# A change to a kernel

A Trainium2 kernel in raw Bass. Each change is traced through the code before it is run; then its result is given, and at the end why.

## The inputs

The reference program's inputs, by name, type and shape:

~~~text
L0_attn_x: float32 [4, 512, 128]
L0_attn_W_state: float32 [128, 128]
L0_attn_b_state: float32 [128]
L0_attn_W_gate: float32 [128, 128]
L0_attn_b_gate: float32 [128]
L0_ffn_ln1_w: float32 [128]
L0_ffn_ln1_b: float32 [128]
L0_ffn_in_proj_w: float32 [384, 128]
L0_ffn_in_proj_b: float32 [384]
L0_ffn_out_proj_w: float32 [128, 128]
L0_ffn_out_proj_b: float32 [128]
L0_ffn_ln2_w: float32 [128]
L0_ffn_ln2_b: float32 [128]
L0_ffn_router_w: float32 [8, 128]
L0_ffn_w1: float32 [8, 128, 256]
L0_ffn_w2: float32 [8, 256, 128]
L1_attn_w_qkv: float32 [128, 3072]
L1_attn_b_qkv: float32 [3072]
L1_attn_w_out: float32 [1024, 128]
L1_attn_b_out: float32 [128]
L1_ffn_Wp1: float32 [128, 128]
L1_ffn_bp1: float32 [128]
L1_ffn_Wp2: float32 [128, 8]
L1_ffn_bp2: float32 [8]
L1_ffn_W1: float32 [8, 128, 256]
L1_ffn_b1: float32 [8, 256]
L1_ffn_W2: float32 [8, 256, 128]
L1_ffn_b2: float32 [8, 128]
L1_ffn_Wo: float32 [128, 128]
L1_ffn_bo: float32 [128]
~~~

## The kernel

This version passes the check below. Parts that the changes do not touch are left out, as marked.

~~~python
from contextlib import ExitStack
import numpy as np
import concourse.bass as bass
from concourse import mybir
ALU = mybir.AluOpType
ACT = mybir.ActivationFunctionType
F32 = mybir.dt.float32
F32R = mybir.dt.float32r
I32 = mybir.dt.int32
X = mybir.AxisListType.X
P = 128
B, T, D = 4, 512, 128
CH = T // P
BD = B * D
H0, HD0 = 16, 8
E = 8
F = 256
FT = F // P
H1, HD1 = 16, 64
PAIRS = H1 // 2
UNIT = 256
UNITS = B * T // UNIT
TB = P // H1
KB = UNIT // TB
MB = KB // 4
VECTOR_SPREADS = (4, 6)
OB = MB // 2
EPS = 1e-5
NEG = -3.0e38
MASKED = -1.0e30
XNT_STEP = (0, 19, 28, 37)
PX_STEP = (0, 27, 35, 46)
ATT_EXP_STEP = (53, 69, 88, 105)
ATTT_STEP = (98, 120, 143, 168)
H2T_STEP = (134, 151, 174, 194)
ROUTER_EXP_STEP = 204
MOE_STEP = 207
MOE_PERIOD = 9
GATE_TANH_STEP = [MOE_STEP + MOE_PERIOD * c + 1 for c in range(CH)]
MOE_LAG = 20
FREE_US = 0.3
COPY_BANKS = 2
COPIES = ([(kind, c) for c in range(CH) for kind in ("xnT", "px")]
          + [("attT", 0), ("attT", 1), ("h2T", 0), ("attT", 2), ("h2T", 1), ("attT", 3), ("h2T", 2), ("h2T", 3)])
COPY_AT = {use: n for n, use in enumerate(COPIES)}
MISC_BANKS = 4
MISC = ([("bias", 0, 0)] + [("qkv", 0, b) for b in range(B)] + [("qkv", 1, b) for b in range(B)]
# ... lines 48 to 50 left out
MISC_AT = {use: n for n, use in enumerate(MISC)}
def build(nc, ins, out):
    with ExitStack() as ctx:
        def sb(name, *shape, dt=F32):
            return ctx.enter_context(nc.sbuf_tensor(name, list(shape), dt))
        def sem(name):
            return ctx.enter_context(nc.semaphore(name))
        bank = [ctx.enter_context(nc.psum_tensor(f"bank{i}", [P, 512], F32)) for i in range(8)]
        first = ExitStack()
        def first_sb(name, *shape):
            return first.enter_context(nc.sbuf_tensor(name, list(shape), F32))
        w_qkv = first_sb("w_qkv", P, 3, H1 * HD1)
        xnT = first_sb("xnT", P, CH, B, P)
        sc = first_sb("sc", P, CH, B, B, H0)
        w_in = first_sb("w_in", P, 3 * D)
        rows0 = first_sb("rows0", P, 5 * D)
        first.close()
        w_lo = sb("w_lo", P, 3, H1 * HD1, dt=F32R)
        w_hi = sb("w_hi", P, 3, H1 * HD1, dt=F32R)
        xc_hi = sb("xc_hi", P, UNIT, dt=F32R)
        xc_lo = sb("xc_lo", P, UNIT, dt=F32R)
        spare_words = sb("spare_words", P, 512)
        ident = sb("ident", P, P)
        w_state = sb("w_state", P, D)
        w_gate = sb("w_gate", P, D)
        w_op = sb("w_op", P, D)
        w_router = sb("w_router", P, E)
        w1 = sb("w1", P, E * F)
        w2 = sb("w2", P, E, FT, D)
        cols0 = sb("cols0", P, 5)
        bqk = sb("bqk", P, 2, PAIRS)
        bq8 = sb("bq8", P, PAIRS)
        bv_row = sb("bv_row", P, H1 * HD1)
        w_out = sb("w_out", P, PAIRS, D)
# ... lines 85 to 94 left out
        def over(tensor, shape, first=0):
            flat = tensor[:]
            while len(flat.shape) > 2:
                free = "abcd"[:len(flat.shape) - 1]
                flat = flat.rearrange(f"p {' '.join(free)} -> p {' '.join(free[:-2])} ({free[-2]} {free[-1]})")
            names = "abcd"[:len(shape)]
            flat = flat[:, first:first + int(np.prod(shape))]
            return flat.rearrange(f"p ({' '.join(names)}) -> p {' '.join(names)}", **dict(zip(names, shape)))
# ... lines 103 to 150 left out
        d_early = sem("early_weights_loaded")
# ... lines 152 to 156 left out
        consts = sem("constants_ready")
# ... lines 158 to 192 left out
        bc_done = sem("scaled_biases_ready")
        p1_ready = sem("policy_hidden_ready")
        a1_ready = sem("policy_gelu_ready")
        p2_ready = sem("policy_logits_ready")
        sel_ready = sem("expert_chosen")
        f_ready = sem("ffn1_hidden_ready")
        f_gelu = sem("ffn1_gelu_ready")
        r_ready = sem("ffn1_reasoned_ready")
        r_done = sem("ffn1_reasoned_read")
        o_ready = sem("ffn1_out_ready")
        z1_ready = sem("ffn1_sum_ready")
        tz1_ready = sem("ffn1_tanh_ready")
        mix1_ready = sem("ffn1_gate_ready")
        xnb2_ready = sem("xn2_plus_bias_ready")
        qT = over(heads_words, (UNIT, H1), CH * B * 3 * D)
        kT = over(sums_words, (UNIT, H1))
        xc = sb("xc", P, UNIT)
        posb = sb("posb", P, PAIRS, P)
        vt = over(xn_tok, (2, H1 * HD1))
        vb = over(w2, (KB, HD1))
        sc1 = over(heads_words, (KB, H1), CH * B * 3 * D + UNIT * H1)
        m1 = over(heads_words, (3, KB), CH * B * 3 * D + UNIT * H1 + KB * H1)
        pex = over(w1, (4, 4, P)).rearrange("p r k (t g) -> p r k t g", t=TB)
        ptT = over(heads_words, (2, 4, P))
        onT = over(z_tok, (UNIT, PAIRS))
        v_dram = nc.dram_tensor("v_by_token", (2, P, H1 * HD1), F32, kind="Internal").ap()
        S, TR, O, PR = bank[0:2], bank[2:4], [bank[4], bank[7]], bank[5:7]
        FB = [bank[2], bank[3], bank[4], bank[7]]
        HALVES = [slice(0, KB // 2), slice(KB // 2, KB)]
        YB = [bank[0], bank[1], bank[7], bank[4]]
        QB = [bank[5], bank[2], bank[4], bank[5]]
        KB4 = [bank[6], bank[3], bank[7], bank[6]]
        VB = [bank[0], bank[1], bank[6], bank[5]]
        w_split = sem("w_qkv_split")
        halves_ready = sem("unit_split")
        empty_unit = sem("empty_unit_ready")
        masks_in = sem("masks_loaded")
        xc_ready = sem("unit_staged")
        posb_ready = sem("positions_ready")
        q_ready = sem("q_projected")
        q_free = sem("q_copied")
        k_ready = sem("k_projected")
        k_free = sem("k_copied")
        v_ready = sem("v_projected")
        v_free = sem("v_copied")
        v_out = sem("v_stored")
        v_in = sem("v_by_block_loaded")
        vb_free = sem("v_by_block_used")
        v_made = sem("v_of_next_unit_made")
        score = sem("scores_ready")
        sc_max = sem("block_scores_ready")
        sc_sub = sem("unit_scores_centred")
        sc_exp = sem("unit_exp_ready")
        prob = sem("unit_probs_ready")
        small = sem("softmax_step")
        small_split = sem("split_step")
        spread_v = sem("vector_spread_probs")
        spread_p = sem("gpsimd_spread_probs")
        turned = sem("probs_turned")
        tcopy = sem("turned_probs_copied")
        pvd = sem("pv_ready")
        even_copied = sem("values_of_even_blocks_copied")
        odd_copied = sem("values_of_odd_blocks_copied")
        s_ready = sem("attention_output_ready")
        s_free = sem("attention_output_read")
        gated = sem("output_step")
        y_done = sem("tile_output_ready")
        def tile_of(t, n):
            return t[:].rearrange("p c b d -> p (c b) d")[:, bass.ds(n, 1), :].rearrange("p a d -> p (a d)")
        def wait_spread(engine, u, m):
            if m in VECTOR_SPREADS:
                engine.wait_ge(spread_v, len(VECTOR_SPREADS) * u + VECTOR_SPREADS.index(m) + 1)
            else:
                others = [n for n in range(MB) if n not in VECTOR_SPREADS]
                engine.wait_ge(spread_p, len(others) * u + others.index(m) + 1)
        def copy_of(n, half, h):
            src = O[n % 2][half * HD1:(half + 1) * HD1, :].rearrange("p (k t q h) -> p k t q h", k=4, t=TB, h=2)
            dst = onT[h * HD1:(h + 1) * HD1, n * 64:(n + 1) * 64, :].rearrange("p (k j t) q -> p k j (t q)", k=4, j=2)
            return dst[:, :, half, :], src[:, :, :, :, h].rearrange("p k t q -> p k (t q)")
        block = ctx.enter_context(nc.Block())
        def misc_bank(use):
            return bank[3 + MISC_AT[use] % MISC_BANKS]
        def turn_bank(c):
            return bank[7] if c < CH - 1 else bank[1]
        def copy_bank(use):
            return bank[1 + COPY_AT[use] % COPY_BANKS]
        @block.sync
        def _(sp):
            xs = ins["x"].rearrange("b (c p) d -> p c b d", p=P)
            for c in range(CH):
                sp.dma_start(x_tok[:, c], xs[:, c]).then_inc(d_x[c], 16)
                if c == 0:
# ... lines 285 to 287 left out
                    for dst, name in early:
                        sp.dma_start(dst, ins[name]).then_inc(d_early, 16)
            sp.dma_start(w1[:], ins["w1"]).then_inc(d_moe, 16)
            sp.dma_start(w2[:], ins["w2"]).then_inc(d_moe, 16)
# ... lines 292 to 294 left out
            for dst, name in late:
                sp.dma_start(dst, ins[name]).then_inc(d_late, 16)
            sp.wait_ge(hg_ready, FT * CH * E)
            wide = [HD1, UNIT // TB, TB * H1]
# ... lines 299 to 302 left out
            sp.wait_ge(xn2T_done, 1)
            sp.dma_start(xc[:], xn2T[:, 0, :]).then_inc(xc_ready, 16)
            def v_store():
                sp.dma_start(v_dram.rearrange("b p n -> p b n"), vt[:]).then_inc(v_out, 16)
            def v_load():
                sp.dma_start(vb[:], v_dram.rearrange("b (k t) (g d) -> (t g) (b k) d", t=TB, d=HD1)
                             ).then_inc(v_in, 16)
            def y_store(u):
                sp.dma_start(out[bass.ds(u, 1), :, :, :].rearrange("u b p d -> p (u b) d"),
                             s_all[:].rearrange("p c b d -> p (c b) d")[:, bass.ds(2 * u, 2), :]).then_inc(d_out, 16)
# ... lines 313 to 318 left out
            sp.wait_ge(xn2T_done, CH)
            sp.dma_start(xc[:], xn2T[:, 1, :]).then_inc(xc_ready, 16)
            sp.wait_ge(v_free, 4)
            v_store()
            sp.wait_ge(v_out, 16)
            v_load()
            with sp.Fori(0, UNITS - 1) as u:
                sp.wait_ge(v_free, 4 * u + 8)
                sp.sem_inc(v_made, 1)
                sp.wait_ge(v_in, u * 16 + 16)
# ... lines 329 to 342 left out
        N_EARLY, N_MOE, N_LATE = 7 * 16, 2 * 16, 12 * 16
        @block.gpsimd
        def _(gp):
# ... lines 346 to 355 left out
            def own(ins_):
                steps[0] += 1
                ins_.then_inc(pool, 1)
                gp.wait_ge(pool, steps[0])
            def deviation(ln, c):
                gp.wait_ge(var_ready, ln * CH + c + 1)
                nc.gpsimd.tensor_tensor(rstd[:, ln, c, :], var[:, ln, c, :], exps[:], ALU.pow).then_inc(rstd_ready, 1)
            def second_norm(c):
                gp.wait_ge(rstd_ready, c + 1)
                own(nc.gpsimd.tensor_tensor(again[:, c, :], mv[:, 0, c, :, 1], rstd[:, 0, c, :], ALU.mult))
                own(nc.gpsimd.tensor_tensor(again[:, c, :], again[:, c, :], rstd[:, 0, c, :], ALU.mult))
                own(nc.gpsimd.tensor_scalar(again[:, c, :], again[:, c, :], EPS, None, ALU.add))
                nc.gpsimd.tensor_tensor(again[:, c, :], again[:, c, :], exps[:], ALU.pow).then_inc(again_ready, 1)
# ... lines 369 to 378 left out
            def qk_products(c):
                gp.wait_ge(misc_free, MISC_AT[("qkv", c, B - 1)] + 1)
                n = 0
                for s in range(B):
                    q = qkv[:, c, s:s + 1, 0:D].broadcast_to([P, s + 1, D])
                    ins_ = nc.gpsimd.tensor_tensor(prod[:, c, n:n + s + 1, :], q, qkv[:, c, 0:s + 1, D:2 * D], ALU.mult)
                    n += s + 1
                ins_.then_inc(qk_prod, 1)
            def pv_products(c):
                gp.wait_ge(prob_ready, c + 1)
                n = 0
                for s in range(B):
                    for u in range(s + 1):
                        prb = sc[:, c, s, u, :].unsqueeze(2).broadcast_to([P, H0, HD0])
                        dst = att[:, c, 0, :] if s == 0 else prod[:, c, n, :]
                        ins_ = nc.gpsimd.tensor_tensor(
                            dst.rearrange("p (h d) -> p h d", h=H0), prb,
                            qkv[:, c, u, 2 * D:3 * D].rearrange("p (h d) -> p h d", h=H0), ALU.mult)
                        n += 1
                ins_.then_inc(pv_prod, 1)
            def plus_bias(c):
                gp.wait_ge(normed, c + 1)
                nc.gpsimd.tensor_tensor(
                    xnb[:, c], xn_tok[:, c], rows0[:, 3 * D:4 * D].unsqueeze(1).broadcast_to([P, B, D]),
                    ALU.add).then_inc(xnb_ready, 1)
            plus_bias(0)
            plus_bias(1)
# ... lines 406 to 422 left out
            def positions_of(chunk):
                nc.gpsimd.tensor_tensor(posb[:], chunk.broadcast_to([P, PAIRS, P]),
                                        bqk[:, 1, :].unsqueeze(2).broadcast_to([P, PAIRS, P]),
                                        ALU.add).then_inc(posb_ready, 1)
# ... lines 427 to 436 left out
            def spread_pool(u, m):
                gp.wait_ge(turned, u * MB + m + 1)
                nc.gpsimd.tensor_tensor(
                    pex[:, m % 4], sc1[:, 4 * m:4 * m + 4, :].unsqueeze(2).broadcast_to([P, 4, TB, H1]),
                    own_token[:].unsqueeze(1).unsqueeze(3).broadcast_to([P, 4, TB, H1]), ALU.mult).then_inc(spread_p, 1)
            def output(u, b):
                s = tile_of(s_all, 2 * u + b)
                gp.wait_ge(s_free, 2 * u + b + 3)
                nc.gpsimd.tensor_tensor(s, s, tile_of(z1, 2 * u + b), ALU.mult).then_inc(gated, 1)
                gp.wait_ge(gated, 2 * u + b + 1)
                nc.gpsimd.tensor_tensor(s, s, tile_of(x_tok, 2 * u + b), ALU.add).then_inc(y_done, 1)
# ... lines 448 to 467 left out
        def _(pe):
            def fill(use):
                n = MISC_AT[use]
                if n >= MISC_BANKS:
                    pe.wait_ge(misc_free, n - MISC_BANKS + 1)
                return misc_bank(use)
            def turn(dst, src):
                for b in range(B):
                    mm = pe.transpose(dst[:, b * P:(b + 1) * P], src[:, b, :], ident[:])
                return mm
            def fill_copy(use):
                n = COPY_AT[use]
                if n >= COPY_BANKS:
                    pe.wait_ge(copied, n - COPY_BANKS + 1)
                return copy_bank(use)
            def turn_xn(c):
                pe.wait_ge(normed, c + 1)
                turn(fill_copy(("xnT", c)), xn_tok[:, c]).then_inc(copy_ready, 1)
            def proj_px(c):
                dst = fill_copy(("px", c))
                pe.wait_ge(copied, COPY_AT[("xnT", c)] + 1)
                pe.matmul(dst[:], w_state[:], xnT[:, c].rearrange("p b t -> p (b t)"),
                          start=True, stop=True).then_inc(copy_ready, 1)
            def per_token(use, lhs, rhs, n):
                dst = fill(use)
                for b in range(B):
                    mm = pe.matmul(dst[:, b * n:(b + 1) * n], lhs[:, b, :], rhs, start=(b == 0), stop=(b == B - 1),
                                   skip_group_check=True)
                mm.then_inc(misc_ready, 1)
            def heads(c):
                for b in range(B):
                    pe.matmul(fill(("qkv", c, b))[:, 0:3 * D], xnT[:, c, b, :], w_in[:],
                              start=True, stop=True).then_inc(misc_ready, 1)
            def turn_att(c):
                pe.wait_ge(att_ready, c + 1)
                turn(fill_copy(("attT", c)), att[:, c]).then_inc(copy_ready, 1)
            def gate(c):
                per_token(("gate", c, 0), xnT[:, c], w_gate[:], D)
            def proj(c):
                pe.wait_ge(copied, COPY_AT[("attT", c)] + 1)
                per_token(("proj", c, 0), attT[:, c], w_op[:], D)
            def turn_h2(c):
                pe.wait_ge(normed, CH + c + 1)
                turn(fill_copy(("h2T", c)), z_tok[:, c]).then_inc(copy_ready, 1)
            def router(c):
                pe.wait_ge(copied, COPY_AT[("h2T", c)] + 1)
                per_token(("router", c, 0), h2T[:, c], w_router[:], E)
# ... lines 515 to 549 left out
            def hidden(i):
                c, e = divmod(i, E)
                for f in range(FT):
                    n = FT * i + f
                    if n < 4:
                        pe.wait_ge(misc_free, len(MISC))
                        pe.wait_ge(copied, len(COPIES))
                    else:
                        pe.wait_ge(hg_ready, n - 3)
                    pe.matmul(bank[1 + n % 4][:], w1[:, (e * F + f * P):(e * F + (f + 1) * P)],
                              h2T[:, c].rearrange("p b t -> p (b t)"), start=True, stop=True).then_inc(hm_ready, 1)
            def mix_out(i):
                e = i % E
                pe.wait_ge(hg_ready, FT * (i + 1))
                if i >= 2:
                    pe.wait_ge(y_free, i - 1)
                for f in range(FT):
                    for b in range(B):
                        mm = pe.matmul(bank[5 + i % 2][:, b * D:(b + 1) * D],
                                       hg[:, (FT * i + f) % 4, b * P:(b + 1) * P], w2[:, e, f, :],
                                       start=(f == 0 and b == 0), stop=(f == FT - 1), skip_group_check=True)
                mm.then_inc(y_ready, 1)
            def turn_state(c):
                pe.wait_ge(chain_state, (c + 1) * P)
                if c:
                    pe.wait_ge(xn2T_done, c)
                turn(turn_bank(c), state[:, c]).then_inc(sT_ready, 1)
            def turn_xn2(c):
                pe.wait_ge(normed, 2 * CH + c + 1)
                pe.wait_ge(sT_free, c + 1)
                turn(turn_bank(c), xn2_tok[:, c]).then_inc(xn2T_ready, 1)
# ... lines 581 to 590 left out
            turn_xn2(CH - 2)
            def w_parts(part, cols):
                return w_hi[:, part, cols], w_lo[:, part, cols]
            def product(dst, left, right, start, stop):
                pairs = [(left[0], right[0]), (left[0], right[1]), (left[1], right[0])]
                for n, (lhs, rhs) in enumerate(pairs):
                    mm = pe.matmul(dst, lhs, rhs, start=start and n == 0, stop=stop and n == 2, skip_group_check=True)
                return mm
            def project_heads(u, part, quads, whole=False):
                ready = (q_ready, k_ready)[part]
                for quad in quads:
                    if quad == 3:
                        pe.wait_ge((q_free, k_free)[part], 4 * u + 1)
                    elif quad == 2 and not whole:
                        pe.wait_ge(z1_ready, B)
                    elif quad == 0 and not whole:
                        if part == 0:
                            pe.wait_ge(halves_ready, u)
                        pe.wait_ge(s_free, 2 * (u - 1) + part + 1)
                    for j in range(2):
                        col = (2 * quad + j) * P
                        dst = (QB, KB4)[part][quad][:, j * UNIT:(j + 1) * UNIT]
                        if whole:
                            mm = pe.matmul(dst, w_qkv[:, part, col:col + P], xc[:],
                                           start=(j == 0), stop=(j == 1), skip_group_check=True)
                        else:
                            mm = product(dst, w_parts(part, slice(col, col + P)), (xc_hi[:], xc_lo[:]), j == 0, j == 1)
                    mm.then_inc(ready, 1)
            def project_v(u, n, whole=False):
                b, half = divmod(n, 2)
                if n == 2:
                    pe.wait_ge(k_free, 4 * u + 4)
                elif n == 3:
                    pe.wait_ge(q_free, 4 * u + 4)
                elif not whole:
                    pe.wait_ge(z1_ready, B)
                    pe.wait_ge(sc_max, u * MB)
                cols, tokens = slice(half * 512, (half + 1) * 512), slice(b * P, (b + 1) * P)
                if whole:
                    mm = pe.matmul(VB[n][:], xc[:, tokens], w_qkv[:, 2, cols], start=True, stop=True)
                else:
                    mm = product(VB[n][:], (xc_hi[:, tokens], xc_lo[:, tokens]), w_parts(2, cols), True, True)
                mm.then_inc(v_ready, 1)
            def scores(u, m, first=False):
                if not first or m >= 2:
                    pe.wait_ge(sc_max, u * MB + m - 1)
                for i in range(4):
                    cols = slice((4 * m + i) * TB, (4 * m + i + 1) * TB)
                    mm = pe.matmul(S[m % 2][:, i * P:(i + 1) * P], qT[:, cols, :].rearrange("p t h -> p (t h)"),
                                   kT[:, cols, :].rearrange("p t h -> p (t h)"),
                                   start=(i == 0), stop=(i == 3), skip_group_check=True)
                mm.then_inc(score, 1)
            def turn_probs(u, m, last=False):
                wait_spread(pe, u, m)
                if m == 0 and not last:
                    pe.wait_ge(q_free, 4 * u + 6)
                if m == 1 and not last:
                    pe.wait_ge(k_free, 4 * u + 6)
                pe.wait_ge(tcopy, u * MB + m + 1)
                for i in range(4):
                    mm = pe.transpose(TR[m % 2][:, i * P:(i + 1) * P],
                                      pex[:, m % 4, i].rearrange("p t g -> p (t g)"), ident[:])
                mm.then_inc(turned, 1)
            def values(u, last=False):
                for m in range(MB):
# ... lines 656 to 669 left out
                    for i in range(4):
                        half, col = i % 2, 2 * (m % 2) + i // 2
                        mm = pe.matmul(O[m // 2 % 2][half * HD1:(half + 1) * HD1, col * P:(col + 1) * P],
                                       vb[:, 4 * m + i, :], ptT[:, m % 2, i], start=(col == 0), stop=(col == 3),
                                       skip_group_check=True)
                    mm.then_inc(pvd, 1)
                    if not last and m in (1, 3):
                        project_v(u + 1, 2 + m // 2)
            def attention_out(u, b, last=False):
                pe.wait_ge(even_copied, u * OB + 2 * b + 4)
                pe.wait_ge(odd_copied, u * OB + 2 * b + 4)
                if last:
                    pe.wait_ge(s_free, 2 * u + b + 1)
                else:
                    pe.wait_ge(v_free, 4 * u + 8 - b)
                for p in range(PAIRS):
                    mm = pe.matmul(PR[b][:, 0:D], onT[:, b * P:(b + 1) * P, p], w_out[:, p, :],
                                   start=(p == 0), stop=(p == PAIRS - 1))
                mm.then_inc(s_ready, 1)
            pe.wait_ge(d_late, N_LATE)
            pe.wait_ge(y_free, CH * E)
# ... lines 691 to 701 left out
            xn2T_cb = xn2T[:, 0:UNITS, :].rearrange("p u t -> p (u t)").rearrange("p (c b t) -> p c b t", c=CH, b=B)
            pe.matmul(bank[2][:, 0:B], w_p1[:], xn2T_cb[:, CH - 1, :, P - 1], start=True, stop=True).then_inc(p1_ready, 1)
            project_v(0, 0, whole=True)
            project_v(0, 1, whole=True)
            pe.wait_ge(a1_ready, 1)
            pe.wait_ge(k_free, 2)
            for b in range(B):
                mm = pe.matmul(bank[3][0:1, b * E:(b + 1) * E], a1[:, b:b + 1], w_p2[:],
                               start=(b == 0), stop=(b == B - 1), skip_group_check=True)
            mm.then_inc(p2_ready, 1)
            project_v(0, 2, whole=True)
            project_v(0, 3, whole=True)
            pe.wait_ge(masks_in, 32)
            pe.wait_ge(q_free, 4)
            pe.wait_ge(v_free, 2)
            for m in range(MB):
                scores(0, m, first=True)
# ... lines 719 to 727 left out
            for b in range(B):
# ... lines 729 to 731 left out
                else:
                    pe.wait_ge(v_free, 4)
                for f in range(FT):
                    mm = pe.matmul(bank[5 + b % 2][:], ew[:, b, F + f * D:F + (f + 1) * D], hg1[:, b, f, :],
                                   start=(f == 0), stop=(f == FT - 1))
                mm.then_inc(r_ready, 1)
            pe.wait_ge(sc_max, MB)
            for b in range(B):
                pe.wait_ge(r_done, b + 1)
                for t in range(CH):
                    mm = pe.matmul(YB[b][:, t * D:(t + 1) * D], rT[:, b, t * P:(t + 1) * P], w_o[:],
                                   start=(t == 0), stop=(t == CH - 1), skip_group_check=True)
                mm.then_inc(o_ready, 1)
            pe.wait_ge(halved, 2)
            pe.wait_ge(w_split, 6)
# ... lines 747 to 758 left out
                turn_probs(u, 1)
                values(u)
                for m in range(MB):
                    scores(u + 1, m)
                    if m == MB // 2 - 1:
                        attention_out(u, 1)
            turn_probs(UNITS - 1, 0, last=True)
            turn_probs(UNITS - 1, 1, last=True)
            values(UNITS - 1, last=True)
            attention_out(UNITS - 1, 1, last=True)
        @block.scalar
        def _(act):
            def halves(t):
                return t.rearrange("p b t -> p (b t)")
            def copy_half(use, h, dst, bias=None, scale=1.0):
                c = use[1]
                if h == 0:
                    act.wait_ge(copy_ready, COPY_AT[use] + 1)
                cols = slice(h * 256, (h + 1) * 256)
                o, i = halves(dst[:, c])[:, cols], copy_bank(use)[:, cols]
                ins_ = (nc.scalar.copy(o, i) if bias is None else
                        nc.scalar.activation(o, i, ACT.Identity, bias=bias, scale=scale))
                if h:
                    ins_.then_inc(copied, 1)
            def side(t):
                for c in range(CH):
                    for h in range(2):
                        if c and t == XNT_STEP[c] + h:
                            copy_half(("xnT", c), h, xnT)
                        if c and t == PX_STEP[c] + h:
                            copy_half(("px", c), h, px, cols0[:, 0:1])
                        if t == ATTT_STEP[c] + h:
# ... lines 791 to 831 left out
            for t in range(T):
                act.wait_ge(chain_sum, t + 1)
                nc.scalar.activation(state[:, t // P, :, t % P], bank[0][:, 0:B], ACT.Tanh).then_inc(chain_state, 1)
                side(t)
            for t in range(T, MOE_STEP + MOE_PERIOD * E * CH + MOE_LAG + 3):
                side(t)
            def q_copy(u, quads, pairs=(0, 1)):
                for quad in quads:
                    act.wait_ge(q_ready, 4 * u + quad + 1)
                    for j in pairs:
                        for h in range(2):
                            pair = 2 * quad + j
                            rows = slice(h * HD1, (h + 1) * HD1)
                            q = nc.scalar.activation(qT[0:HD1, :, 2 * pair + h], QB[quad][rows, j * UNIT:(j + 1) * UNIT],
                                                     ACT.Identity, bias=bq8[rows, pair:pair + 1],
                                                     scale=float(HD1) ** -0.5)
                    if pairs[-1] == 1:
                        q.then_inc(q_free, 1)
            def exponential(u, h):
                act.wait_ge(sc_sub, 2 * u + h + 1)
                nc.scalar.activation(sc1[:, HALVES[h]], sc1[:, HALVES[h]], ACT.Exp).then_inc(sc_exp, 1)
            def even_copy(u, n):
                act.wait_ge(pvd, u * MB + 2 * n + 4)
                if n % 2 == 0:
                    act.wait_ge(s_ready, 2 * u + n // 2 + 1)
                for h in range(2):
                    dst, src = copy_of(n, 0, h)
                    o = nc.scalar.copy(dst, src)
                o.then_inc(even_copied, 1)
            def values(u, last=False):
                for m in range(MB):
                    if m in (1, 2) and not last:
                        q_copy(u + 1, (3,), (m - 1,))
                    act.wait_ge(turned, u * MB + m + 5)
                    act.wait_ge(pvd, u * MB + m + 1)
                    nc.scalar.copy(ptT[:, m % 2].rearrange("p k c -> p (k c)"), TR[m % 2][:]).then_inc(tcopy, 1)
                    if m >= 2 and m % 2 == 0:
                        even_copy(u, m // 2 - 1)
                even_copy(u, OB - 1)
            act.wait_ge(bc_done, 2)
            q_copy(0, range(4))
            act.wait_ge(p1_ready, 1)
            nc.scalar.activation(a1[:], bank[2][:, 0:B], ACT.Gelu, bias=b_p1[:]).then_inc(a1_ready, 1)
            for b in range(B):
                act.wait_ge(d_exp[b], 16)
# ... lines 877 to 896 left out
        def _(dve):
            count = [0]
            def own(ins_):
                count[0] += 1
                ins_.then_inc(vec, 1)
                return count[0]
            def stats_of(ln, c, src, b):
                own(nc.vector.bn_stats(stats[:, ln, c, b, :], src[:, c, b, :]))
            def aggr_of(ln, c, b, done):
                dve.wait_ge(vec, done)
                return own(nc.vector.bn_aggr(mv[:, ln, c, b, :], stats[:, ln, c, b, :]))
            def variance(ln, c, done):
                dve.wait_ge(vec, done)
                nc.vector.tensor_scalar(var[:, ln, c, :], mv[:, ln, c, :, 1], EPS, None, ALU.add).then_inc(var_ready, 1)
            def read(use):
                dve.wait_ge(misc_ready, MISC_AT[use] + 1)
                return misc_bank(use)
            def flat(t):
                return t.rearrange("p b t -> p (b t)")
            def ln_stats(ln, c, src):
                for b in range(B):
                    stats_of(ln, c, src, b)
                    yield 0.2
                base = count[0] - B
                for b in range(B):
                    last = aggr_of(ln, c, b, base + b + 1)
                    if b % 2:
                        yield 0.15
                variance(ln, c, last)
                yield 0.07
            def norm(ln, c, src, dst):
                dve.wait_ge(rstd_ready, ln * CH + c + 1)
                for b in range(B):
                    ins_ = nc.vector.tensor_scalar(dst[:, c, b, :], src[:, c, b, :], mv[:, ln, c, b, 0:1],
                                                   rstd[:, ln, c, b:b + 1], ALU.subtract, ALU.mult)
                    if b == B - 1:
                        ins_.then_inc(normed, 1)
                        if ln == 0 and c:
                            assert slot[0] < XNT_STEP[c], (c, slot)
                    yield 0.2
# ... lines 937 to 943 left out
            def until(t):
                while slot[0] < t:
                    yield None
# ... lines 947 to 977 left out
            def pause(steps):
                yield from until(slot[0] + steps)
            def evac_xn2T(c):
                dve.wait_ge(xn2T_ready, c + 1)
                for h in range(2):
                    ins_ = nc.vector.tensor_copy(xn2T[:, 2 * c + h, :], turn_bank(c)[:, h * UNIT:(h + 1) * UNIT])
                    if h:
                        ins_.then_inc(xn2T_done, 1)
                    yield 0.34
            def heads(c):
                dve.wait_ge(again_ready, c + 1)
                for b in range(B):
                    nc.vector.scalar_tensor_tensor(out=qkv[:, c, b, :], in0=read(("qkv", c, b))[:, 0:3 * D],
                                                   scalar=again[:, c, b:b + 1], in1=rows0[:, 0:3 * D],
                                                   op0=ALU.mult, op1=ALU.add).then_inc(misc_free, 1)
                    yield 0.47
            def att_scores(c):
# ... lines 995 to 1010 left out
            def att_probs(c):
                yield from until(ATT_EXP_STEP[c] + 1)
                dve.wait_ge(pe_ready, c + 1)
                last = own(nc.vector.tensor_reduce(rs0[:, c], sc[:, c].rearrange("p s u h -> p s h u"), X, ALU.add))
                yield 0.34
                dve.wait_ge(vec, last)
                last = own(nc.vector.reciprocal(rs0[:, c], rs0[:, c]))
                yield 0.47
                dve.wait_ge(vec, last)
                nc.vector.tensor_tensor(sc[:, c], sc[:, c], rs0[:, c].unsqueeze(2).broadcast_to([P, B, B, H0]),
                                        ALU.mult).then_inc(prob_ready, 1)
                yield 0.34
            def att_values(c):
                dve.wait_ge(pv_prod, c + 1)
                n = 1
                for s in range(1, B):
                    ins_ = nc.vector.tensor_reduce(att[:, c, s, :], prod[:, c, n:n + s + 1, :].rearrange("p u e -> p e u"),
                                                   X, ALU.add)
                    n += s + 1
                    if s < B - 1:
                        yield 0.2 + 0.13 * s
                ins_.then_inc(att_ready, 1)
                assert slot[0] < ATTT_STEP[c], (c, slot)
                yield 0.6
            def gate_sum(c):
                for h in range(2):
                    i = slice(2 * h, 2 * h + 2)
                    ins_ = nc.vector.tensor_tensor(
                        tg[:, c, i], read(("gate", c, 0))[:, h * 256:(h + 1) * 256].rearrange("p (b d) -> p b d", b=2),
                        rows0[:, 4 * D:5 * D].unsqueeze(1).broadcast_to([P, 2, D]), ALU.add)
                    if h:
                        ins_.then_inc(misc_free, 1)
                        assert slot[0] < GATE_TANH_STEP[c], (c, slot)
                    yield 0.34
            def attention_sum(c):
                dve.wait_ge(xnb_ready, c + 1)
                for h in range(2):
                    i = slice(2 * h, 2 * h + 2)
                    ins_ = nc.vector.tensor_tensor(flat(x1[:, c, i]), read(("proj", c, 0))[:, h * 256:(h + 1) * 256],
                                                   flat(xnb[:, c, i]), ALU.add)
                    if h:
                        ins_.then_inc(misc_free, 1)
                    yield 0.34
                dve.wait_ge(misc_free, MISC_AT[("proj", c, 0)] + 1)
                yield from ln_stats(1, c, x1)
            def second(c):
                yield from norm(1, c, x1, z_tok)
                assert slot[0] < H2T_STEP[c], (c, slot)
            def logits(c):
                ins_ = nc.vector.tensor_copy(lg[:, c * B:(c + 1) * B, :],
                                             read(("router", c, 0))[:, 0:B * E].rearrange("p (b e) -> p b e", b=B))
                ins_.then_inc(misc_free, 1)
                yield 0.1
            def side():
# ... lines 1065 to 1117 left out
                def wide(v):
                    return v.unsqueeze(2).broadcast_to([P, CH * B, E])
# ... lines 1120 to 1126 left out
                def first_max(src, top, n, hot):
                    m = own(nc.vector.tensor_tensor(hot[:], src[:], wide(top), ALU.is_equal))
                    dve.wait_ge(vec, m)
                    m = own(nc.vector.tensor_tensor(hot[:], hot[:], fall, ALU.mult))
                    yield 0.2
                    dve.wait_ge(vec, m)
                    m = own(nc.vector.tensor_reduce(r16[:, n], hot[:], X, ALU.max))
                    dve.wait_ge(vec, m)
                    own(nc.vector.tensor_tensor(hot[:], hot[:], wide(r16[:, n]), ALU.is_equal))
                    yield 0.2
# ... lines 1137 to 1158 left out
                def constants():
                    dve.wait_ge(d_late, N_LATE)
                    nc.vector.tensor_scalar(rows1[:, D:2 * D], rows1[:, D:2 * D], 0.3, None, ALU.mult).then_inc(bc_done, 1)
                    yield 0.2
                    nc.vector.tensor_scalar(bq8[:], bqk[:, 0, :], float(HD1) ** -0.5, None, ALU.mult).then_inc(bc_done, 1)
                    yield 0.2
                spare = constants()
# ... lines 1166 to 1195 left out
            for t in range(T):
# ... lines 1197 to 1203 left out
                if t and t % P == 0:
                    dve.wait_ge(copied, COPY_AT[("px", t // P)] + 1)
                nc.vector.tensor_tensor(bank[0][:, 0:B], px[:, t // P, :, t % P], prev, ALU.add).then_inc(chain_sum, 1)
                slot[0] = t
                budget = min(budget + FREE_US, FREE_US)
                while budget > 0.12:
                    spent = next(work, None)
                    if spent is None:
                        break
                    budget -= spent
            slot[0] = 10 ** 6
            for _ in work:
                pass
            def k_copy(u, quad, halves=(0, 1)):
                dve.wait_ge(k_ready, 4 * u + quad + 1)
                if quad == 0:
                    dve.wait_ge(posb_ready, u + 1)
                for h in halves:
                    rows = slice(h * HD1, (h + 1) * HD1)
                    pairs = slice(2 * quad, 2 * quad + 2)
                    for b in range(2):
                        k = nc.vector.tensor_tensor(
                            kT[0:HD1, b * P:(b + 1) * P, 4 * quad + h:4 * quad + h + 3:2].rearrange("p t j -> p j t"),
                            KB4[quad][rows, :].rearrange("p (j b t) -> p j b t", j=2, b=2)[:, :, b, :],
                            posb[rows, pairs, :], ALU.add)
                if halves[-1] == 1:
                    k.then_inc(k_free, 1)
            def v_copy(u, n):
                b, half = divmod(n, 2)
                cols = slice(half * 512, (half + 1) * 512)
                dve.wait_ge(v_ready, 4 * u + n + 1)
                nc.vector.tensor_tensor(vt[:, b, cols], VB[n][:], bv_row[:, cols], ALU.add).then_inc(v_free, 1)
            def per_block(t):
                return t.unsqueeze(2).broadcast_to([P, KB // 2, H1])
            def block_scores(u, m):
                dve.wait_ge(score, u * MB + m + 1)
                nc.vector.tensor_reduce(sc1[:, 4 * m:4 * m + 4, :],
                                        S[m % 2][:].rearrange("p (k t g) -> p k g t", k=4, t=TB), X, ALU.max
                                        ).then_inc(sc_max, 1)
            def centre(u, h):
                k = HALVES[h]
                dve.wait_ge(sc_max, u * MB + (h + 1) * MB // 2)
                nc.vector.tensor_reduce(m1[:, 0, k], sc1[:, k], X, ALU.max).then_inc(small, 1)
                dve.wait_ge(small, u * 5 + h + 1)
                nc.vector.tensor_tensor(sc1[:, k], sc1[:, k], per_block(m1[:, 0, k]), ALU.subtract).then_inc(sc_sub, 1)
            def sums(u, h):
                dve.wait_ge(sc_exp, 2 * u + h + 1)
                nc.vector.tensor_reduce(m1[:, 1, HALVES[h]], sc1[:, HALVES[h]], X, ALU.add).then_inc(small, 1)
            def probs(u):
                dve.wait_ge(small, u * 5 + 4)
                nc.vector.reciprocal(m1[:, 2], m1[:, 1]).then_inc(small, 1)
                dve.wait_ge(small, u * 5 + 5)
                for k in HALVES:
                    nc.vector.tensor_tensor(sc1[:, k], sc1[:, k], per_block(m1[:, 2, k]), ALU.mult).then_inc(prob, 1)
            def spread_vector(u, m):
                if m == VECTOR_SPREADS[0]:
                    dve.wait_ge(prob, 2 * u + 2)
                dve.wait_ge(turned, u * MB + m + 1)
                nc.vector.tensor_tensor(
                    pex[:, m % 4], sc1[:, 4 * m:4 * m + 4, :].unsqueeze(2).broadcast_to([P, 4, TB, H1]),
                    own_token[:].unsqueeze(1).unsqueeze(3).broadcast_to([P, 4, TB, H1]), ALU.mult).then_inc(spread_v, 1)
            def odd_copy(u, n):
                dve.wait_ge(pvd, u * MB + 2 * n + 4)
                if n % 2 == 0:
                    dve.wait_ge(s_ready, 2 * u + n // 2 + 1)
                for h in range(2):
                    dst, src = copy_of(n, 1, h)
                    o = nc.vector.tensor_copy(dst, src)
                o.then_inc(odd_copied, 1)
            def output(u, b):
                dve.wait_ge(s_ready, 2 * u + b + 3)
                nc.vector.tensor_tensor(tile_of(s_all, 2 * u + b), PR[b][:, 0:D], rows1[:, 0:D],
                                        ALU.add).then_inc(s_free, 1)
            for _ in evac_xn2T(CH - 2):
                pass
# ... lines 1279 to 1298 left out
            dve.wait_ge(vec, m)
            m = own(nc.vector.tensor_reduce(rt[:, 3, :, 0], eq, X, ALU.max))
            dve.wait_ge(vec, m)
            nc.vector.tensor_scalar(sel[:], rt[:, 3, :, 0], -1.0, float(E), ALU.mult, ALU.add).then_inc(sel_ready, 1)
            v_copy(0, 2)
            v_copy(0, 3)
            for m in range(MB):
                block_scores(0, m)
            centre(0, 0)
            centre(0, 1)
            def split_unit(n):
                dve.wait_ge(xc_ready, n * 16 + 32)
                nc.vector.tensor_copy(xc_hi[:], xc[:]).then_inc(small_split, 1)
                dve.wait_ge(small_split, n + 1)
                nc.vector.tensor_tensor(xc_lo[:], xc[:], xc_hi[:].bitcast(F32), ALU.subtract).then_inc(halves_ready, 1)
            dve.wait_ge(v_ready, 4)
            dve.wait_ge(xnb2_ready, CH)
            for n in range(6):
                part, cols = n // 2, slice(n % 2 * 512, (n % 2 + 1) * 512)
                m = own(nc.vector.tensor_copy(w_hi[:, part, cols], w_qkv[:, part, cols]))
                dve.wait_ge(vec, m)
                nc.vector.tensor_tensor(w_lo[:, part, cols], w_qkv[:, part, cols], w_hi[:, part, cols].bitcast(F32),
                                        ALU.subtract).then_inc(w_split, 1)
            split_unit(0)
            for b in range(B):
                dve.wait_ge(d_exp[b], 16)
                dve.wait_ge(r_ready, b + 1)
                nc.vector.tensor_scalar(rT[:, b, :], bank[5 + b % 2][:], ew[:, b, 2 * F + 2:2 * F + 3], None,
                                        ALU.add).then_inc(r_done, 1)
            dve.sem_inc(s_free, 2)
            dve.wait_ge(xnb2_ready, CH)
            for b in range(B):
                dve.wait_ge(o_ready, b + 1)
                nc.vector.scalar_tensor_tensor(out=z1[:, :, b, :], in0=YB[b][:].rearrange("p (c d) -> p c d", c=CH),
                                               scalar=0.3, in1=xnb2[:, :, b, :], op0=ALU.mult, op1=ALU.add).then_inc(z1_ready, 1)
            for b in range(B):
                dve.wait_ge(tz1_ready, b + 1)
# ... lines 1336 to 1376 left out
def positions():
    p = np.arange(T, dtype=np.float32)[:, None]
    div = np.exp(np.arange(0, HD1, 2, dtype=np.float32) * np.float32(-(np.log(10000.0) / HD1))).astype(np.float32)
    ang = (p * div).astype(np.float32)
    pe = np.zeros((T, HD1), np.float32)
    pe[:, 0::2] = np.sin(ang)
    pe[:, 1::2] = np.cos(ang)
    both = np.concatenate([pe.T, pe.T], 0).reshape(P, CH, P)
    return np.concatenate([both.repeat(2, 1), both[:, :1]], 1)
def block_masks():
    own = np.zeros((HD1, TB, H1), np.float32)
    own[np.arange(TB), np.arange(TB)] = 1.0
    others = np.zeros_like(own)
    others[:TB] = np.where(own[:TB] == 1.0, 0.0, MASKED)
    return own.reshape(HD1, P), others.reshape(HD1, P)
def kernel(**inputs):
    import concourse.bacc as bacc
    from concourse.bass_utils import run_bass_kernel_spmd
    a = {k: np.asarray(v) for k, v in inputs.items()}
    def rows(*vs):
        return np.broadcast_to(np.concatenate(vs)[None, :], (P, sum(v.size for v in vs)))
    wq = a["L1_attn_w_qkv"].reshape(D, H1, 3, HD1).transpose(0, 2, 1, 3).reshape(D, 3, H1 * HD1)
# ... lines 1399 to 1426 left out
    for name, v in data.items():
        v = np.ascontiguousarray(v)
        arrays[f"in_{name}"] = v
        ins[name] = nc.dram_tensor(f"in_{name}", v.shape, mybir.dt.from_np(v.dtype), kind="ExternalInput").ap()
    out = nc.dram_tensor("out_x", (UNITS, 2, P, D), F32, kind="ExternalOutput").ap()
# ... lines 1432 to 1435 left out
~~~

## The check

Each version is built for the chip and then run in the instruction-level simulator with its race detector on. The run must end, and the outputs must be finite and agree with the reference within bounds. A version can fail by a data race, a semaphore race, a deadlock, NaN or inf, wrong values, a read of memory that it has not written, or a refusal by the build. The simulator fills memory that was never written with NaN and refuses most reads of bytes that still belong to an earlier tile. The race detector takes semaphore waits and drains, with what follows from them, as order. Queue order serves between TensorE's matmuls and transposes, except in the row-tile case below; on another engine it does not order a compute instruction's write after an earlier compute instruction's read, whatever the distance. It also counts as data races, when nothing orders them, two engines on one PSUM bank and 32-partition quadrant, reads included; two matmuls from different row tiles of one tiling mode into one bank and quadrant; and two Pool instructions in which different Q7 cores both read or both write the same 16 partitions, the cores being counted from each operand's start partition. A wait on an engine's compute instruction covers its earlier compute instructions. Most reads of SBUF or PSUM bytes last written under another tensor's name are refused, padding included.

## Change 1, to the kernel above

~~~diff
--- before.py
+++ after.py
@@ -69,7 +69,6 @@
         w_hi = sb("w_hi", P, 3, H1 * HD1, dt=F32R)
         xc_hi = sb("xc_hi", P, UNIT, dt=F32R)
         xc_lo = sb("xc_lo", P, UNIT, dt=F32R)
-        spare_words = sb("spare_words", P, 512)
         ident = sb("ident", P, P)
         w_state = sb("w_state", P, D)
         w_gate = sb("w_gate", P, D)
@@ -202,7 +201,6 @@
         o_ready = sem("ffn1_out_ready")
         z1_ready = sem("ffn1_sum_ready")
         tz1_ready = sem("ffn1_tanh_ready")
-        mix1_ready = sem("ffn1_gate_ready")
         xnb2_ready = sem("xn2_plus_bias_ready")
         qT = over(heads_words, (UNIT, H1), CH * B * 3 * D)
         kT = over(sums_words, (UNIT, H1))
@@ -220,9 +218,9 @@
         FB = [bank[2], bank[3], bank[4], bank[7]]
         HALVES = [slice(0, KB // 2), slice(KB // 2, KB)]
         YB = [bank[0], bank[1], bank[7], bank[4]]
-        QB = [bank[5], bank[2], bank[4], bank[5]]
-        KB4 = [bank[6], bank[3], bank[7], bank[6]]
-        VB = [bank[0], bank[1], bank[6], bank[5]]
+        Q_BANKS = [bank[5], bank[2], bank[4], bank[5]]
+        K_BANKS = [bank[6], bank[3], bank[7], bank[6]]
+        V_BANKS = [bank[0], bank[1], bank[6], bank[5]]
         w_split = sem("w_qkv_split")
         halves_ready = sem("unit_split")
         empty_unit = sem("empty_unit_ready")
@@ -245,7 +243,7 @@
         sc_exp = sem("unit_exp_ready")
         prob = sem("unit_probs_ready")
         small = sem("softmax_step")
-        small_split = sem("split_step")
+        xc_hi_made = sem("unit_high_half_ready")
         spread_v = sem("vector_spread_probs")
         spread_p = sem("gpsimd_spread_probs")
         turned = sem("probs_turned")
@@ -609,7 +607,7 @@
                         pe.wait_ge(s_free, 2 * (u - 1) + part + 1)
                     for j in range(2):
                         col = (2 * quad + j) * P
-                        dst = (QB, KB4)[part][quad][:, j * UNIT:(j + 1) * UNIT]
+                        dst = (Q_BANKS, K_BANKS)[part][quad][:, j * UNIT:(j + 1) * UNIT]
                         if whole:
                             mm = pe.matmul(dst, w_qkv[:, part, col:col + P], xc[:],
                                            start=(j == 0), stop=(j == 1), skip_group_check=True)
@@ -627,9 +625,9 @@
                     pe.wait_ge(sc_max, u * MB)
                 cols, tokens = slice(half * 512, (half + 1) * 512), slice(b * P, (b + 1) * P)
                 if whole:
-                    mm = pe.matmul(VB[n][:], xc[:, tokens], w_qkv[:, 2, cols], start=True, stop=True)
+                    mm = pe.matmul(V_BANKS[n][:], xc[:, tokens], w_qkv[:, 2, cols], start=True, stop=True)
                 else:
-                    mm = product(VB[n][:], (xc_hi[:, tokens], xc_lo[:, tokens]), w_parts(2, cols), True, True)
+                    mm = product(V_BANKS[n][:], (xc_hi[:, tokens], xc_lo[:, tokens]), w_parts(2, cols), True, True)
                 mm.then_inc(v_ready, 1)
             def scores(u, m, first=False):
                 if not first or m >= 2:
@@ -842,7 +840,7 @@
                         for h in range(2):
                             pair = 2 * quad + j
                             rows = slice(h * HD1, (h + 1) * HD1)
-                            q = nc.scalar.activation(qT[0:HD1, :, 2 * pair + h], QB[quad][rows, j * UNIT:(j + 1) * UNIT],
+                            q = nc.scalar.activation(qT[0:HD1, :, 2 * pair + h], Q_BANKS[quad][rows, j * UNIT:(j + 1) * UNIT],
                                                      ACT.Identity, bias=bq8[rows, pair:pair + 1],
                                                      scale=float(HD1) ** -0.5)
                     if pairs[-1] == 1:
@@ -1224,7 +1222,7 @@
                     for b in range(2):
                         k = nc.vector.tensor_tensor(
                             kT[0:HD1, b * P:(b + 1) * P, 4 * quad + h:4 * quad + h + 3:2].rearrange("p t j -> p j t"),
-                            KB4[quad][rows, :].rearrange("p (j b t) -> p j b t", j=2, b=2)[:, :, b, :],
+                            K_BANKS[quad][rows, :].rearrange("p (j b t) -> p j b t", j=2, b=2)[:, :, b, :],
                             posb[rows, pairs, :], ALU.add)
                 if halves[-1] == 1:
                     k.then_inc(k_free, 1)
@@ -1232,7 +1230,7 @@
                 b, half = divmod(n, 2)
                 cols = slice(half * 512, (half + 1) * 512)
                 dve.wait_ge(v_ready, 4 * u + n + 1)
-                nc.vector.tensor_tensor(vt[:, b, cols], VB[n][:], bv_row[:, cols], ALU.add).then_inc(v_free, 1)
+                nc.vector.tensor_tensor(vt[:, b, cols], V_BANKS[n][:], bv_row[:, cols], ALU.add).then_inc(v_free, 1)
             def per_block(t):
                 return t.unsqueeze(2).broadcast_to([P, KB // 2, H1])
             def block_scores(u, m):
@@ -1308,8 +1306,8 @@
             centre(0, 1)
             def split_unit(n):
                 dve.wait_ge(xc_ready, n * 16 + 32)
-                nc.vector.tensor_copy(xc_hi[:], xc[:]).then_inc(small_split, 1)
-                dve.wait_ge(small_split, n + 1)
+                nc.vector.tensor_copy(xc_hi[:], xc[:]).then_inc(xc_hi_made, 1)
+                dve.wait_ge(xc_hi_made, n + 1)
                 nc.vector.tensor_tensor(xc_lo[:], xc[:], xc_hi[:].bitcast(F32), ALU.subtract).then_inc(halves_ready, 1)
             dve.wait_ge(v_ready, 4)
             dve.wait_ge(xnb2_ready, CH)
~~~

### Trace

1. The hunks, in order.
   - Hunk 1 drops `spare_words`, [128, 512] fp32, an SBUF tensor between `xc_lo` and `ident`. Every later tensor moves.
   - Hunk 2 drops the semaphore `mix1_ready`.
   - Hunk 3 renames `QB`, `KB4`, `VB` to `Q_BANKS`, `K_BANKS`, `V_BANKS`. The bank lists are bank5/2/4/5, bank6/3/7/6 and bank0/1/6/5 before and after.
   - Hunk 4 renames `small_split` to `xc_hi_made`.
   - Hunks 5 and 6 use the new bank names in `project_heads` and `project_v`.
   - Hunks 7 to 9 use them in `q_copy`, `k_copy` and `v_copy`.
   - Hunk 10 uses `xc_hi_made` in `split_unit`.

2. Bank renames. `project_heads` writes `(Q_BANKS, K_BANKS)[part][quad]`. For part 0 the quads give banks 5, 2, 4, 5; for part 1 they give 6, 3, 7, 6. `q_copy` reads `Q_BANKS[quad]` and `k_copy` reads `K_BANKS[quad]`, the same entries. `V_BANKS[n]` gives 0, 1, 6, 5 for the writer and for `v_copy`. No printed line still names `QB`, `KB4` or `VB`; the plain `KB` is the number 32 and is untouched. Bank, wait and increment are unchanged at every printed site.

3. `split_unit(n)`. The copy `nc.vector.tensor_copy(xc_hi[:], xc[:]).then_inc(xc_hi_made, 1)` brings the count to 1 for n = 0, and `dve.wait_ge(xc_hi_made, n + 1)` asks for 1. For n = 1 both are 2. The last n has the same relation if calls are consecutive, as before. The semaphore has one incrementer in print. The subtraction reads `xc_hi` only after the wait, which closes the same-engine read-after-write that the Trainium skill's page "VectorE: DVE Perf Modes" says needs a semaphore.

4. `mix1_ready`. Its declaration is the only printed occurrence. The steps around the ffn1 gate fall in omitted lines, so a use there cannot be checked. Nothing printed waits on it or increments it.

5. `spare_words`. No printed line reads or writes it. Does it nevertheless serve as a place holder? The lines before it are an overlay: `first = ExitStack()`, five tensors through `first_sb`, then `first.close()`, which gives the space back, after which `w_lo` and the rest are allocated from the same base. Bytes per partition, counted from that base:
   - `w_qkv` 3 x 1024 x 4 = 12288, at 0 to 12288.
   - `xnT` 4 x 4 x 128 x 4 = 8192, at 12288 to 20480.
   - `sc` 4 x 4 x 4 x 16 x 4 = 4096, at 20480 to 24576.
   - `w_in` 384 x 4 = 1536, at 24576 to 26112.
   - `rows0` 640 x 4 = 2560, at 26112 to 28672.

6. The second generation in the passing code:
   - `w_lo` 12288, at 0 to 12288, exactly over `w_qkv`.
   - `w_hi` 12288, at 12288 to 24576, over `xnT` and `sc`.
   - `xc_hi` 1024, at 24576 to 25600.
   - `xc_lo` 1024, at 25600 to 26624.
   - `spare_words` 2048, at 26624 to 28672.
   The sum is 28672, equal to the first generation to the byte. `ident` therefore began just after `rows0`.

7. The second generation after the change: `ident` is 128 x 4 = 512 bytes at 26624 to 27136, `w_state` at 27136 to 27648, `w_gate` at 27648 to 28160, `w_op` at 28160 to 28672. `w_router` starts at 28672, outside the overlay. In columns of `rows0`, `xc_lo` covers 0 to 127, `ident` 128 to 255, `w_state` 256 to 383, `w_gate` 384 to 511 and `w_op` 512 to 639.

8. Are the lifetimes apart, as they are for `w_hi` over `xnT`? `w_hi` and `w_lo` are written after `v_ready` 4 and the first phase, in the split loop. `xc_hi` and `xc_lo` are likewise written in `split_unit`, after that. The four tensors newly in the overlay are different:
   - `ident` is the operand of `turn`, used by `turn_xn(c)` from the very start, and again by `turn_probs` to the end.
   - `w_state` is read by `proj_px(c)` before the chain can run.
   - `w_gate` is read by `gate(c)` and `w_op` by `proj(c)`.
   - `rows0` is read in the same phase: columns 0 to 383 as `in1` in `heads(c)`, columns 384 to 511 in `plus_bias(c)`, columns 512 to 639 in `gate_sum(c)`.
   So chunk 0 alone needs `w_state` for `px` and `rows0[:, 256:384]` for the value bias, from the same bytes. They cannot both hold.

9. Who writes these bytes, and in what order? The early loads are issued by `for dst, name in early: sp.dma_start(dst, ins[name]).then_inc(d_early, 16)`, with no wait between issues. The list itself is left out; `N_EARLY` is 7 x 16, so it has seven loads. Some weights could be in another list, but `w_state` must be in SBUF before the recurrence and `rows0` before `heads(0)`. If both are among the seven, both DMAs are in flight together. The Trainium skill's page "DMA: Bandwidth & Descriptors" states that DMAs through the same engine are not ordered and that only the completion semaphore orders them. Their destinations share bytes 27136 to 27648 on all 128 partitions. That is a write against a write with nothing between them.

10. Could an unseen arrangement order them? No printed wait stands within the early loop, and `d_early` is one count shared by all its loads. If `ident` is instead made on chip under `consts`, its write meets the `rows0` DMA at 26624 to 27136, and no printed line makes either wait for the other. Even an ordered sequence would leave the first-written tensor overwritten before its reader, and the reader would meet bytes last written under another name. That refusal is the second way to fail, and it lies behind the conflicting writes in time, because readers wait for the loads to finish.

11. Space and shapes elsewhere: total SBUF use falls by 2048 bytes, so no allocation limit is newly at risk. The tensors after `w_op` keep their sizes and merely sit 2048 bytes lower. The `over(...)` views take their base from the tensors they alias, so they move with them and keep their overlaps.

12. Weighing. The renames and the two semaphore edits change nothing in the printed lines. The removed tensor was the filler that kept `ident`, `w_state`, `w_gate` and `w_op` off the last 2048 bytes of `rows0`. Overlapping loads, issued without waits between them, are met first, before any compute reads them. A data race is the forecast. A refused read of another tensor's bytes is the runner-up, should the detector see the writes as ordered.

Verdict before the run: it fails with a data race (chance of passing: 3 in 100).

### Result

The version failed with a data race.

~~~text
RaceCondition: Single-core race (core 0)
WRITE(rows0) without proper synchronization with prior op WRITE(ident) which is Pool instruction #8, but this WRITE is only synchronized with Pool instructions through #4. The current op is SDMA packets on HWDGE queue of SP (qSPDynamicHW) engines 0,1,2,3,4,5,6,7,8,9,10,11,12,13,14,15 (#4 on engine 0).
Prior Instruction I-211 :  PL TensorScalarAffineSelect out=[dt.float32@ident_set:[[128, 128], [1, 128]]] in=[R[Pool_val_1065353216_212], dt.float32@ident_set:[[128, 128], [1, 128]]] base=0 pattern=[[-1, 128]] channel_multiplier=1 compare_op=AluOpType.not_equal fill_value=nan  update:S[constants_ready]++1
Current Instruction I-56 :  SP DMACopy out=[dt.float32@rows0_set:[[640, 128], [1, 640]]] in=[dt.float32@in_rows0_set:[[640, 128], [1, 640]]] queue=qSPDynamicHW mode=Copy oob_is_err=True cce_op=AluOpType.bypass single_packet=False ant_dge_precooked=True  update:S[early_weights_loaded]+=16
~~~

## Trying a fix

Step 10 already found this fault: `ident`, made by Pool under `constants_ready`, meets the `rows0` load. The message's write of `ident` is Pool instruction #8; the SP load of `rows0` is synchronized only through #4. Steps 5 to 7 give the bytes, 26624 to 27136. The repair tried here restores 2048 bytes before `ident`.

~~~diff
--- before.py
+++ after.py
@@ -70,4 +70,5 @@
         xc_hi = sb("xc_hi", P, UNIT, dt=F32R)
         xc_lo = sb("xc_lo", P, UNIT, dt=F32R)
+        spare_words = sb("spare_words", P, 512)
         ident = sb("ident", P, P)
         w_state = sb("w_state", P, D)
~~~

With `spare_words` back, the second generation again sums to 28672 bytes and `ident` starts just after `rows0`, so the two writes share nothing. Every address returns to that of the passing version, whose space total fitted. The renames stay and match at every printed site. What remains is a use of `mix1_ready`, `QB`, `KB4`, `VB` or `small_split` in a left-out line; the build reached the simulator without such a refusal, so this weighs little. Chance of passing: 97 in 100.

The patched version passed the check.

The run confirms that with `spare_words` back the race is gone and the renames pass; the patched version was not run on a chip. The patch cures the fault by separating the bytes, adding no order. It gives up one part of the change, the removal of `spare_words`. By the byte sums, the filler could also stand between `xc_hi` and `xc_lo`, a place that no run tested. That no left-out line which the build executes uses a removed name was already shown by the first run: Python would have refused such a name while building, before the simulator started.

## Why change 1 failed

The rule comes from the check and the message: two writes of the same bytes need an order. Before the change `spare_words` made it unnecessary, because it filled the last 2048 bytes over `rows0` and `ident` started at 28672.

A chip would be harmed too, by the code itself. `turn` needs `ident` while `heads` needs columns 0 to 383 of `rows0`, and both cannot hold in the same bytes, whichever write lands last. No chip run is shown (not run).

The trace in hindsight. Steps 5 to 7 decided it; their byte sums recount correctly. Step 12 is false in "Overlapping loads, issued without waits between them, are met first": the reported pair is one SP load and one Pool instruction. Step 10 had named that pair, conditionally, as "made on chip under `consts`". The result settles that doubt: the Pool instruction that writes `ident` increments `constants_ready`. Step 9 rested on the left-out early list; the message confirms `rows0` on `early_weights_loaded`, but a conflict between the `w_state` and `rows0` loads was not reported and stays open. The refused read of another tensor's bytes was not reached (not run). The patched version has neither overlap, since its second generation again fills 28672 bytes before `ident`.

To carry over. When an apparently unused SBUF tensor is removed after an early `close()`, add up both generations in bytes and check whether any tensor of the second now shares bytes with one of the first while their uses overlap in time or have no order between them.
